# A change to a kernel

A Trainium2 kernel in Tile. Each change is traced through the code before it is run; then its result is given, and at the end why.

## The inputs

From the reference program:

~~~python
kernel_name = 'mk_gnn_ffn_d4_gnn_r16_cf23c2'
~~~

The reference program's inputs, by name, type and shape:

~~~text
x: float32 [625, 512]
src: int32 [10000]
dst: int32 [10000]
edge_weight: float32 [10000]
L0_gnn_W: float32 [512, 512]
L0_gnn_b: float32 [512]
L0_ffn_ln1_g: float32 [512]
L0_ffn_ln1_b: float32 [512]
L0_ffn_Wq: float32 [512, 512]
L0_ffn_bq: float32 [512]
L0_ffn_Wk: float32 [512, 512]
L0_ffn_bk: float32 [512]
L0_ffn_Wv: float32 [512, 512]
L0_ffn_bv: float32 [512]
L0_ffn_Wo: float32 [512, 512]
L0_ffn_bo: float32 [512]
L0_ffn_gate_W: float32 [512, 8]
L0_ffn_gate_b: float32 [8]
L0_ffn_W1: float32 [8, 512, 2048]
L0_ffn_b1: float32 [8, 2048]
L0_ffn_W2: float32 [8, 2048, 512]
L0_ffn_b2: float32 [8, 512]
L1_gnn_W: float32 [512, 512]
L1_gnn_b: float32 [512]
L1_ffn_ln_g: float32 [512]
L1_ffn_ln_b: float32 [512]
L1_ffn_wg_group: float32 [512, 4]
L1_ffn_wg_inner: float32 [4, 512, 8]
L1_ffn_W1: float32 [4, 8, 512, 128]
L1_ffn_b1: float32 [4, 8, 128]
L1_ffn_W2: float32 [4, 8, 128, 512]
L1_ffn_b2: float32 [4, 8, 512]
L1_ffn_gln_g: float32 [4, 512]
L1_ffn_gln_b: float32 [4, 512]
L2_gnn_gate_W: float32 [512, 4]
L2_gnn_gate_b: float32 [4]
L2_gnn_Wl: float32 [4, 2, 512, 512]
L2_gnn_bl: float32 [4, 2, 512]
L2_gnn_Wr: float32 [4, 2, 512, 512]
L2_ffn_W_ih: float32 [4, 2048, 512]
L2_ffn_W_hh: float32 [4, 2048, 512]
L2_ffn_b_ih: float32 [4, 2048]
L2_ffn_b_hh: float32 [4, 2048]
L2_ffn_W_sel: float32 [4, 1536]
L2_ffn_b_sel: float32 [4]
L3_gnn_W1: float32 [512, 1024]
L3_gnn_b1: float32 [1024]
L3_gnn_W2: float32 [1024, 512]
L3_gnn_b2: float32 [512]
L3_ffn_pos_w: float32 [512, 1, 3]
L3_ffn_pos_b: float32 [512]
L3_ffn_qkv_w: float32 [1536, 512]
L3_ffn_qkv_b: float32 [1536]
L3_ffn_wo_w: float32 [512, 512]
L3_ffn_wo_b: float32 [512]
~~~

## The kernel

This version passes the check below. Parts that the changes do not touch are left out, as marked.

~~~python
from contextlib import ExitStack
import concourse.bass as bass
import concourse.tile as tile
from concourse import mybir
from concourse.bass import ds
from concourse._compat import with_exitstack
F32 = mybir.dt.float32
F16 = mybir.dt.float16
BF16 = mybir.dt.bfloat16
I32 = mybir.dt.int32
U32 = mybir.dt.uint32
AF = mybir.ActivationFunctionType
# ... lines 13 to 15 left out
PSUM = bass.MemoryType.PSUM
DRAM = bass.MemoryType.DRAM
N, D, P, NT = 625, 512, 125, 5
KC = D // 128
HALVES = ((0, 313), (313, 312))
EDGES = 10000
EC = EDGES // P
EPS = 1e-5
NEG = -3.0e38
FAR = -1.0e30
HEADS = 8
# ... lines 27 to 31 left out
class Ctx:
    def __init__(self, tc, ins, out, stack):
# ... lines 34 to 37 left out
        self.dram = pool("scratch", 1, space=DRAM)
        self.stack, self.mid = stack, None
        self.open_mid("right")
        part = self.keep.tile([128, 1], F32, name="part")
        nc.gpsimd.iota(part, pattern=[[0, 1]], base=0, channel_multiplier=1,
                       allow_small_or_imprecise_dtypes=True)
        self.ident = self.keep.tile([128, 128], F32, name="ident")
        nc.vector.tensor_scalar(self.ident, self.iota[:, :128], part, None, op0=ALU.is_equal)
# ... lines 46 to 51 left out
    def open_mid(self, side):
# ... lines 53 to 56 left out
        self.small = pool("small", 2)
# ... lines 58 to 61 left out
    def weight(self, src, a):
        t = self.weights.tile([128, 2048], F32, name="w")
        v = t.rearrange("p (a b) -> p a b", a=a)
        self.nc.sync.dma_start(v, src)
        return v
    def row_bcast(self, pool, src, n, name, bufs=None):
        t = pool.tile([128, n], F32, name=name, **({"bufs": bufs} if bufs else {}))
        self.nc.scalar.dma_start(t, bass.AP(tensor=src.tensor, offset=src.offset, ap=[[0, 128], [1, n]]))
        return t
    def columns(self, pool, ps, src, n, name):
        rows = self.small.tile([128, 128], F32, name="rows")
        self.nc.scalar.dma_start(rows[:n], src)
        return self.flip(pool, ps, rows, n, name)
    def flip(self, pool, ps, rows, n, name):
        pt = ps.tile([128, 512], F32, name="pt")
        self.nc.tensor.transpose(pt[:, :n], rows[:n], self.ident[:n, :n])
        t = pool.tile([128, n], F32, name=name)
        self.nc.vector.tensor_copy(t, pt[:, :n])
        return t
    def rsqrt(self, out, v, shape):
        nc = self.nc
        s = self.small.tile(shape, F32, name="rs_s", tag=f"rs_s{shape[-1]}")
        nc.scalar.activation(s, v, AF.Sqrt)
        nc.vector.reciprocal(out, s)
        nc.vector.tensor_mul(s, out, out)
# ... lines 87 to 109 stand in the diff
            pt = ps.tile([128, 512], F32, name="pt")
            for k in range(KC):
                nc.tensor.transpose(pt[:, k * P:(k + 1) * P], src[:, t, k * 128:(k + 1) * 128],
                                    self.ident[:P, :P])
            self.copy(t, dst[:, :, t * P:(t + 1) * P], pt[:, :KC * P].rearrange("p (k n) -> p k n", k=KC))
    def copy(self, turn, dst, src):
        if turn % 2:
            self.nc.scalar.copy(dst, src)
        else:
            self.nc.vector.tensor_copy(dst, src)
    def top8(self, values, n, pool):
        nc = self.nc
        mx = pool.tile([P, n, 8], F32, name="top_v")
        at = pool.tile([P, n, 8], U32, name="top_i")
        for i in range(n):
            nc.vector.max(mx[:, i], values[:, i])
            nc.vector.max_index(at[:, i], mx[:, i], values[:, i])
        atf = pool.tile([P, n, 8], F32, name="top_f")
        nc.vector.tensor_copy(atf, at)
        return mx, atf
    def one_hot(self, out, atf, i, weight, n):
        nc = self.nc
        cols = self.iota[:P, None, :8].to_broadcast([P, n, 8])
        nc.vector.tensor_tensor(out, cols, atf[:, :, i:i + 1].to_broadcast([P, n, 8]), ALU.is_equal)
        nc.vector.tensor_tensor(out, out, weight.to_broadcast([P, n, 8]), ALU.mult)
# ... lines 135 to 142 left out
    def aggregate_T(self, ps, dst, m, h):
        for f in range(KC):
            for i, (n0, w) in enumerate(HALVES):
                pa = ps.tile([128, 512], F32, name="pa")
                for s in range(NT):
                    self.nc.tensor.matmul(pa[:, :w], h[:, s, f * 128:(f + 1) * 128], m[:, s, n0:n0 + w],
                                          start=s == 0, stop=s == NT - 1)
                self.copy(i, dst[:, f, n0:n0 + w], pa[:, :w])
    def linear(self, out, xT, t, w, start=True, stop=True):
        k_n = w.shape[1]
        for k in range(k_n):
            self.nc.tensor.matmul(out, xT[:, k, t * P:(t + 1) * P], w[:, k, :],
                                  start=start and k == 0, stop=stop and k == k_n - 1)
    def linear_T(self, out, xT, n0, w, wt, c, start=True, stop=True):
        k_n = wt.shape[1]
# ... lines 158 to 213 stand in the diff
    with ExitStack() as st:
        E = st.enter_context
        pool = E(tc.tile_pool(name="g", bufs=1))
        hot = E(tc.tile_pool(name="g_hot", bufs=4))
        pse = E(tc.tile_pool(name="g_ps", bufs=1, space=PSUM))
        ps = E(tc.tile_pool(name="g_ps2", bufs=1, space=PSUM))
        src = pool.tile([P, 2, EC], I32, name="edge_i")
        nc.sync.dma_start(src[:, 0], I["src"].rearrange("(p c) -> p c", p=P))
        nc.sync.dma_start(src[:, 1], I["dst"].rearrange("(p c) -> p c", p=P))
        ew = pool.tile([P, EC], F32, name="edge_w")
        nc.sync.dma_start(ew, I["edge_weight"].rearrange("(p c) -> p c", p=P))
        ef = pool.tile([P, 2, EC], F32, name="edge_f")
        nc.vector.tensor_copy(ef, src)
        iota = pool.tile([P, N], F16, name="iota16")
        nc.vector.tensor_copy(iota, C.iota[:P])
        part = pool.tile([P, 3, EC], F32, name="part")
        short = pool.tile([P, EC], BF16, name="short")
        for k in range(3):
            nc.vector.tensor_copy(short, ew)
            nc.vector.tensor_copy(part[:, k], short)
            if k < 2:
                nc.vector.tensor_sub(ew, ew, part[:, k])
        count = pool.tile([P, NT, N], F32, name="count")
        weighted = pool.tile([P, NT, N], F32, name="weighted")
        def edge_pass(dst, columns, between):
            wide = [pse.tile([P, W0], F32, name=f"wide{t}") for t in range(NT)]
            rest = [pse.tile([P, 4, 128], F32, name=f"rest{i}") for i in range(2)]
            for c in range(EC):
                hs = hot.tile([P, N], BF16, name="hot_src")
                nc.vector.tensor_scalar(hs, iota, ef[:, 0, c:c + 1], None, op0=ALU.is_equal)
                moving = columns(c)
                for t in range(NT):
                    for k, hd in enumerate(moving):
                        first, last = c == 0 and k == 0, c == EC - 1 and k == len(moving) - 1
                        nc.tensor.matmul(wide[t], hs[:, t * P:(t + 1) * P], hd[:, :W0], start=first, stop=last)
                        nc.tensor.matmul(rest[t // 4][:, t % 4, :W1], hs[:, t * P:(t + 1) * P], hd[:, W0:],
                                         start=first and t % 4 == 0, stop=last, skip_group_check=True)
                if between and c % 5 in (1, 3):
                    between.pop(0)()
            for t in range(NT):
                C.copy(t, dst[:, t, :W0], wide[t])
                C.copy(t + 1, dst[:, t, W0:], rest[t // 4][:, t % 4, :W1])
        def hot_dst(c, k=None):
            hd = hot.tile([P, N], BF16, name="hot_dst", tag=f"hot_dst{k}")
            if k is None:
                nc.vector.tensor_scalar(hd, iota, ef[:, 1, c:c + 1], None, op0=ALU.is_equal)
            else:
                nc.vector.tensor_scalar(hd, iota, ef[:, 1, c:c + 1], part[:, k, c:c + 1],
                                        op0=ALU.is_equal, op1=ALU.mult)
            return hd
        edge_pass(count, lambda c: [hot_dst(c)], [])
        T = lambda shape, name: pool.tile(shape, F32, name=name)
# ... lines 266 to 268 left out
        xn, h = T([P, NT, D], "xn"), T([P, NT, D], "h")
        xT = T([128, KC, N], "xT")
        w = C.weight(I["L0_gnn_WT"].rearrange("(k p) n -> p k n", p=128), KC)
        bias = C.row_bcast(pool, I["L0_gnn_b"], D, "bias")
        todo = []
        do = todo.append
# ... lines 275 to 278 left out
        def targets(n0, w_):
            pr = ps.tile([128, 512], F32, name="pt")
            for s in range(NT):
                nc.tensor.matmul(pr[:P, :w_], C.ones[:P, :P], count[:, s, n0:n0 + w_],
                                 start=s == 0, stop=s == NT - 1)
            nc.vector.tensor_copy(drow[:, n0:n0 + w_], pr[:P, :w_])
# ... lines 285 to 296 left out
        def source_row(t):
            if t == 0:
                nc.vector.tensor_mul(ssq, scol, scol)
            dg = C.small.tile([P, P], F32, name="junk")
            nc.vector.tensor_scalar(dg, C.ident[:P, :P], scol[:, t:t + 1], None, op0=ALU.mult)
            pr = ps.tile([128, 512], F32, name="pt")
# ... lines 303 to 307 left out
        def target_col():
            for t in range(NT):
                junk = C.small.tile([P, P], F32, name="junk")
                nc.vector.scalar_tensor_tensor(junk, C.ident[:P, :P], 1.0, trow[:, t * P:(t + 1) * P],
                                               op0=ALU.mult, op1=ALU.mult, accum_out=tcol[:, t:t + 1])
# ... lines 313 to 317 left out
        def turn(t):
            pt = ps.tile([128, 512], F32, name="pt")
            for k in range(KC):
                nc.tensor.transpose(pt[:, k * P:(k + 1) * P], xn[:, t, k * 128:(k + 1) * 128], C.ident[:P, :P])
            nc.scalar.copy(xT[:, :, t * P:(t + 1) * P], pt[:, :KC * P].rearrange("p (k n) -> p k n", k=KC))
        def hidden(t):
            ph = ps.tile([128, 512], F32, name="pt")
            C.linear(ph[:P], xT, t, w)
            nc.vector.tensor_add(h[:, t], ph[:P], bias[:P])
        def layer(t):
            po = ps.tile([128, 512], F32, name="pt")
            C.aggregate(po[:P], m0, t, h)
            nc.vector.scalar_tensor_tensor(C.x[:, t], po[:P], 0.0, C.x[:, t], op0=ALU.max, op1=ALU.add)
        each = lambda f: [do(lambda f=f, t=t: f(t)) for t in range(NT)]
        do(lambda: C.layernorm(xn, C.x))
# ... lines 333 to 338 left out
        do(lambda: [targets(n0, w_) for n0, w_ in HALVES])
# ... lines 340 to 349 left out
def L0_ffn(C):
    nc, tc, I = C.nc, C.tc, C.ins
    E8, FF = 8, 2048
    W = lambda name: I["L0_ffn_" + name]
    with ExitStack() as st:
        E = st.enter_context
        pool = E(tc.tile_pool(name="a", bufs=1))
        xn = pool.tile([P, NT, D], F32, name="xn")
        ring = E(tc.tile_pool(name="a_w", bufs=RING))
        parts = [(e, q, n) for e in range(E8) for q in range(4) for n in ("W1", "W2")]
        loaded = {}
        def load(upto):
            for key in parts[len(loaded):upto]:
                e, q, n = key
                src = W(n)[e, :, q * 512:(q + 1) * 512] if n == "W1" else W(n)[e, q * 512:(q + 1) * 512, :]
                w = ring.tile([128, KC, 512], F32, name="ring")
                nc.sync.dma_start(w, src.rearrange("(k p) n -> p k n", p=128))
                loaded[key] = w
        load(RING)
        C.layernorm(xn, C.x)
# ... lines 370 to 382 stand in the diff
                    for c in range(KC):
                        for n0, n in HALVES:
                            pq = ps.tile([128, 512], F32, name="pq")
                            C.linear_T(pq[:, :n], xT, n0, n, wt, c)
                            nc.scalar.activation(dst[:, c, n0:n0 + n], pq[:, :n], AF.Identity,
                                                 bias=col[:, c:c + 1])
                wt = C.weight(W("Wv").rearrange("(k p) n -> p k n", p=128), KC)
                bv = C.row_bcast(pool, W("bv"), D, "bias", 2)
                for t in range(NT):
# ... lines 392 to 409 stand in the diff
        most = pool.tile([1, 1], I32, name="most")
        with ExitStack() as st2:
            E2 = st2.enter_context
            rpool = E2(tc.tile_pool(name="a_r", bufs=1))
            R = lambda shape, name: rpool.tile(shape, F32, name=name)
            slots = R([P, E8 * SLOTS], "slots")
            nc.gpsimd.iota(slots, pattern=[[1, E8 * SLOTS]], base=0, channel_multiplier=0,
                           allow_small_or_imprecise_dtypes=True)
            place = R([128, E8], "place")
            nc.gpsimd.iota(place, pattern=[[SLOTS, E8]], base=0, channel_multiplier=1,
                           allow_small_or_imprecise_dtypes=True)
# ... lines 421 to 427 left out
            with tc.tile_pool(name="a_ps3", bufs=2, space=PSUM) as ps:
                C.feature_major(ps, tT, t_tok)
                gw = pool.tile([128, KC, E8], F32, name="gw")
                nc.scalar.dma_start(gw, W("gate_W").rearrange("(k p) e -> p k e", p=128))
                gb = C.row_bcast(pool, W("gate_b"), E8, "gb")
                pg = ps.tile([P, NT, E8], F32, name="pg", bufs=1)
                for t in range(NT):
                    C.linear(pg[:, t], tT, t, gw)
                pr = pool.tile([P, NT, E8], F32, name="probs")
                nc.vector.tensor_tensor(pr, pg, gb[:P, None, :].to_broadcast([P, NT, E8]), ALU.add)
                mx = pool.tile([P, NT], F32, name="gmax")
                nc.vector.reduce_max(mx, pr, axis=AX.X)
                nc.vector.tensor_tensor(pr, pr, mx[:, :, None].to_broadcast([P, NT, E8]), ALU.subtract)
                nc.scalar.activation(pr, pr, AF.Exp)
                nc.vector.reduce_sum(mx, pr, axis=AX.X)
                nc.vector.reciprocal(mx, mx)
                nc.vector.tensor_tensor(pr, pr, mx[:, :, None].to_broadcast([P, NT, E8]), ALU.mult)
# ... lines 445 to 447 left out
                nc.vector.tensor_tensor(oh, cols, tf[:, :, 0:1].to_broadcast([P, NT, E8]), ALU.is_equal)
# ... lines 449 to 457 left out
                nc.vector.tensor_scalar(late, rk, float(SLOTS), None, op0=ALU.is_ge)
                nc.vector.scalar_tensor_tensor(slot, tf[:, :, 0], float(SLOTS), rk, op0=ALU.mult, op1=ALU.add)
                nc.vector.scalar_tensor_tensor(slot, late, float(2 * E8 * SLOTS), slot, op0=ALU.mult, op1=ALU.add)
# ... lines 461 to 464 left out
                nc.vector.tensor_mul(mx, gv, late)
                nc.vector.tensor_tensor(sel, oh, mx[:, :, None].to_broadcast([P, NT, E8]), ALU.mult)
                for t in range(NT):
                    nc.vector.tensor_scalar(G[:, t], slots, slot[:, t:t + 1], None, op0=ALU.is_equal)
                for h in range(E8 * SLOTS // 512):
                    for k in range(KC):
                        pt = ps.tile([128, 512], F32, name="pt")
                        for t in range(NT):
                            nc.tensor.matmul(pt, t_tok[:, t, k * 128:(k + 1) * 128], G[:, t, h * 512:(h + 1) * 512],
                                             start=t == 0, stop=t == NT - 1)
                        C.copy(k, xg[:, k, h * 512:(h + 1) * 512], pt)
                for t in range(NT):
                    dg = C.small.tile([P, P], F32, name="junk")
                    nc.vector.tensor_scalar(dg, C.ident[:P, :P], slot[:, t:t + 1], None, op0=ALU.mult)
                    pt = ps.tile([128, 512], F32, name="pt")
                    nc.tensor.matmul(pt[:, :P], C.ones[:P], dg, start=True, stop=True)
                    nc.vector.tensor_copy(srow[:, t * P:(t + 1) * P], pt[:, :P])
                b1 = C.columns(pool, ps, W("b1").rearrange("e (c p) -> (e c) p", p=128), 128, "b1")
            work = E2(tc.tile_pool(name="a_work", bufs=2))
            ps_h = E2(tc.tile_pool(name="a_ps_h", bufs=2, space=PSUM))
            ps_y = E2(tc.tile_pool(name="a_ps_y", bufs=1, space=PSUM))
            ps_o = E2(tc.tile_pool(name="a_ps_o", bufs=1, space=PSUM))
            acc = [ps_o.tile([P, D], F32, name=f"eo{t}") for t in range(NT)]
            state = {}
# ... lines 489 to 501 left out
            def second(e, q):
                load(parts.index((e, q, "W2")) + 1 + RING)
                hid, w2 = state[e, q], loaded[e, q, "W2"]
                if q == 0:
                    state[e] = ps_y.tile([128, D], F32, name="y")
# ... lines 507 to 534 left out
def L0_late(C, pool, tT, sel):
    nc, tc = C.nc, C.tc
    E8 = 8
    W = lambda name: C.ins["L0_ffn_" + name]
    with ExitStack() as st:
        E = st.enter_context
        pool = E(tc.tile_pool(name="al", bufs=1))
        out = pool.tile([P, NT, D], F32, name="out")
        with tc.tile_pool(name="al_ps", bufs=2, space=PSUM) as ps:
# ... lines 544 to 546 left out
            for t in range(NT):
                pt = ps.tile([128, 512], F32, name="pt")
                nc.tensor.transpose(pt[:E8, :P], sel[:, t], C.ident[:P, :P])
                nc.vector.tensor_copy(selT[:, t], pt[:E8, :P])
                po = ps.tile([P, D], F32, name="po")
# ... lines 552 to 556 left out
        ps_o = E(tc.tile_pool(name="al_ps_o", bufs=1, space=PSUM))
        for e in range(E8):
            acc = [ps_o.tile([P, D], F32, name=f"eo{t}") for t in range(NT)]
            for q in range(4):
                w1 = C.weight(W("W1")[e, :, q * 512:(q + 1) * 512].rearrange("(k p) n -> p k n", p=128), KC)
                w2 = C.weight(W("W2")[e, q * 512:(q + 1) * 512, :].rearrange("(k p) n -> p k n", p=128), KC)
                for c in range(4):
                    f = q * 4 + c
                    hid = hid_pool.tile([128, N], F32, name="hid")
                    for n0, n in HALVES:
                        ph = ps_h.tile([128, 512], F32, name="ph")
                        C.linear_T(ph[:, :n], tT, n0, n, w1, c)
                        nc.scalar.activation(hid[:, n0:n0 + n], ph[:, :n], AF.Gelu_apprx_tanh,
                                             bias=b1[:, e * 16 + f:e * 16 + f + 1])
# ... lines 571 to 578 left out
def L1_gnn(C):
    nc, tc, I = C.nc, C.tc, C.ins
    with ExitStack() as st:
        E = st.enter_context
        pool = E(tc.tile_pool(name="b", bufs=1))
        ps = E(tc.tile_pool(name="b_ps", bufs=2, space=PSUM))
        m = C.load_graph(pool, "weighted")
        xn = pool.tile([P, NT, D], F32, name="xn")
# ... lines 587 to 590 left out
        bias = C.row_bcast(pool, I["L1_gnn_b"], D, "bias")
# ... lines 592 to 596 left out
        for t in range(NT):
            po = ps.tile([P, D], F32, name="ph")
# ... lines 599 to 603 left out
def L1_ffn(C):
    nc, tc, I = C.nc, C.tc, C.ins
    G, EX, NG = 4, 8, 5
    W = lambda name: I["L1_ffn_" + name]
    with ExitStack() as st:
        E = st.enter_context
# ... lines 610 to 617 left out
        with tc.tile_pool(name="c_ps", bufs=2, space=PSUM) as ps:
# ... lines 619 to 661 left out
        with tc.tile_pool(name="c_ps1", bufs=2, space=PSUM) as ps:
            for t in range(NT):
                pt = ps.tile([128, 512], F32, name="pt")
# ... lines 665 to 667 left out
            for t in range(NT):
                po = ps.tile([P, D], F32, name="po")
# ... lines 670 to 672 left out
        rows = E(tc.tile_pool(name="c_rows", bufs=2))
# ... lines 674 to 676 left out
        ps_o = E(tc.tile_pool(name="c_ps_o", bufs=1, space=PSUM))
        state = {}
        def first(g, ex):
# ... lines 680 to 687 left out
            src = gates[32 * g + ex:32 * g + ex + 1, :]
            nc.sync.dma_start(iw, bass.AP(tensor=src.tensor, offset=src.offset, ap=[[0, 128], [1, N]]))
            hid = hid_pool.tile([128, N], F32, name="hid")
            for n0, w in HALVES:
                ph = ps_h.tile([128, 512], F32, name="ph")
                C.linear_T(ph[:, :w], zT, n0, w, w1[:, ex % 4], 0)
                nc.scalar.activation(hid[:, n0:n0 + w], ph[:, :w], AF.Relu,
                                     bias=b1[:, g * EX + ex:g * EX + ex + 1])
                nc.vector.tensor_mul(hid[:, n0:n0 + w], hid[:, n0:n0 + w], iw[:, n0:n0 + w])
            state[g, ex] = hid, w2[:, ex % 4]
        def second(g, ex):
            hid, w2 = state[g, ex]
            if ex == 0:
                state[g] = [ps_o.tile([P, D], F32, name=f"acc{t}") for t in range(NT)]
# ... lines 702 to 708 left out
        def norm(g):
            gg = C.row_bcast(rows, W("gln_g")[g], D, "gln_g")
            moe = rows.tile([P, NT, D], F32, name="moe")
            st_ = C.small.tile([P, NT, 6], F32, name="ln_st")
            mv = C.small.tile([P, NT, 2], F32, name="ln_mv")
# ... lines 714 to 727 left out
        for i, step in enumerate(steps):
# ... lines 729 to 732 left out
def L2_gnn(C):
    nc, tc, I = C.nc, C.tc, C.ins
    EX = 4
    W = lambda name: I["L2_gnn_" + name]
    with ExitStack() as st:
        E = st.enter_context
        pool = E(tc.tile_pool(name="d", bufs=1))
        m = C.load_graph(pool, "mean")
        xn = pool.tile([P, NT, D], F32, name="xn")
# ... lines 742 to 744 left out
        with tc.tile_pool(name="d_ps", bufs=2, space=PSUM) as ps:
# ... lines 746 to 771 left out
        work = E(tc.tile_pool(name="d_work", bufs=2))
        ps_h = E(tc.tile_pool(name="d_ps_h", bufs=3, space=PSUM))
        ps_o = E(tc.tile_pool(name="d_ps_o", bufs=4, space=PSUM))
        for e in range(EX):
            wl, wr = (C.weight(W(n)[e, 0].rearrange("(k p) n -> p k n", p=128), KC) for n in ("Wl", "Wr"))
            hT = work.tile([128, KC, N], F32, name="hT")
            for c in range(KC):
                for n0, w in HALVES:
# ... lines 780 to 782 left out
                    nc.scalar.activation(hT[:, c, n0:n0 + w], ph[:, :w], AF.Relu,
                                         bias=bl[:, e * 8 + c:e * 8 + c + 1])
# ... lines 785 to 787 left out
            for t in range(NT):
                po = ps_o.tile([P, D], F32, name="po")
                C.linear(po, hT, t, wl)
                C.copy(t, hw[:, t], po)
            for t in range(NT):
                po = ps_o.tile([P, D], F32, name="po")
# ... lines 794 to 799 left out
def L2_ffn(C):
    nc, tc, I = C.nc, C.tc, C.ins
    S = 4
    W = lambda name: I["L2_ffn_" + name]
# ... lines 804 to 806 left out
    with ExitStack() as st:
        E = st.enter_context
        st1 = E(ExitStack())
        pool = st1.enter_context(tc.tile_pool(name="e", bufs=1))
        wo = [pool.tile([128, KC, D], F32, name="wo0")]
# ... lines 812 to 818 left out
        def split(raw, e, g):
            part = lambda i: wp[e][:, :, i, g]
# ... lines 821 to 824 left out
        with ExitStack() as st2:
            E2 = st2.enter_context
            p2 = E2(tc.tile_pool(name="e_in", bufs=1))
            ps = E2(tc.tile_pool(name="e_ps", bufs=2, space=PSUM))
            xT = p2.tile([128, KC, N], F32, name="xT")
            xn = p2.tile([P, NT, D], F32, name="xn", tag="gates", bufs=2)
# ... lines 831 to 843 left out
            pt = ps.tile([128, 512], F32, name="pt")
            for s in range(4):
                nc.tensor.transpose(pt[:, s * 16:s * 16 + 16], b[:, 0, s::4], C.ident[:16, :16])
            bias = p2.tile([128, 64], F32, name="bias")
# ... lines 848 to 851 left out
            src = W("b_sel")
            nc.scalar.dma_start(bsel[:, :S], bass.AP(tensor=src.tensor, offset=src.offset, ap=[[0, 128], [1, S]]))
            for t in range(NT):
                pt = ps.tile([128, 512], F32, name="pt")
# ... lines 856 to 890 left out
        with ExitStack() as st2:
            E2 = st2.enter_context
            pool = E2(tc.tile_pool(name="e2", bufs=1))
            wp.append(pool.tile([128, KC, 3, 3, D], BF16, name="wp3"))
            wo += [pool.tile([128, KC, D], F32, name=f"wo{e}") for e in range(1, S)]
            with tc.tile_pool(name="e_raw", bufs=2, side="right") as praw:
# ... lines 897 to 901 left out
            state = E2(tc.tile_pool(name="e_state", bufs=1))
            with tc.tile_pool(name="e_ps2", bufs=1, space=PSUM) as ps:
# ... lines 904 to 907 left out
        with tc.tile_pool(name="e_ps3", bufs=2, space=PSUM) as ps:
            for t in range(NT):
                pt = ps.tile([P, D], F32, name="pt")
# ... lines 911 to 914 left out
def recurrence(C, pool, ps, wp, wo, wsel, gx, xs, hist):
    nc, tc = C.nc, C.tc
    S = 4
# ... lines 918 to 933 left out
    po = ps.tile([128, 128], F32, name="po")
# ... lines 935 to 941 left out
    one = C.ones[0:1, 0:1]
# ... lines 943 to 955 left out
    with tc.tile_critical():
        with nc.Block() as block:
            @block.sync
            def _(sync):
# ... lines 960 to 964 left out
            def _(pe):
                with pe.Fori(0, N):
# ... lines 967 to 982 left out
                    def gates(e):
                        for s in range(KC):
                            for i in range(3):
# ... lines 986 to 989 left out
                                if s == i == 0:
                                    pe.sem_clear(every)
                                    pe.sem_inc(sem["st"])
# ... lines 993 to 1009 left out
            def _(act):
# ... lines 1011 to 1019 left out
            def _(dve):
                wait = lambda k: dve.wait_ge(sem[k], 1)
                for b in range(BLOCKS):
# ... lines 1023 to 1031 left out
                    with dve.Fori(0, STEPS) as u:
# ... lines 1033 to 1037 left out
                        dve.tensor_tensor(res, hT, hb[:, :, 0], ALU.subtract).then_inc(sem["r"])
                        dve.tensor_tensor(hb[:, :, GAP], hT, hb[:, :, 0], ALU.subtract).then_inc(sem["r"])
                        dve.wait_ge(sem["r"], 2)
                        dve.tensor_tensor(hb[:, :, 2 * GAP], res, hb[:, :, GAP], ALU.subtract).then_inc(sem["hb"])
                        wait("st").then_inc(sem["st"], -1)
# ... lines 1043 to 1054 left out
                        dve.transpose(col[:, 12:, :32], po.rearrange("p (r s) -> p s r", s=4)).then_inc(sem["to"])
                        wait("fig")
                        dve.tensor_tensor(prod, sfi, cg, ALU.mult).then_inc(sem["pr"])
                        wait("to")
                        dve.tensor_tensor(go, col[:, 12:, 0], col[:, 12:, 3 * GAP], ALU.add).then_inc(sem["ao"])
                        wait("pr")
                        dve.tensor_tensor(cg[:, 0], prod[:, 0], prod[:, 1], ALU.add).then_inc(sem["c"])
                        wait("so")
                        dve.tensor_tensor(wso, wsel[:, 0], so[:, :, None].to_broadcast([128, KC, 8]), ALU.mult
                                          ).then_inc(sem["ws"])
                        wait("th")
                        dve.tensor_tensor(hT, th, so, ALU.mult).then_inc(sem["h"])
# ... lines 1067 to 1075 left out
def L3_gnn(C):
    nc, tc, I = C.nc, C.tc, C.ins
    W = lambda name: I["L3_gnn_" + name]
    K2 = 8
    with ExitStack() as st:
        E = st.enter_context
        pool = E(tc.tile_pool(name="f", bufs=1))
        ps = E(tc.tile_pool(name="f_ps", bufs=2, space=PSUM))
        m = C.load_graph(pool, "sym")
        xn = pool.tile([P, NT, D], F32, name="xn")
        C.layernorm(xn, C.x)
        aT = pool.tile([128, KC, N], F32, name="aT")
        C.aggregate_T(ps, aT, m, xn)
        b1 = C.columns(pool, ps, W("b1").rearrange("(c p) -> c p", p=128), K2, "b1")
        b2 = C.row_bcast(pool, W("b2"), D, "b2")
        hT = pool.tile([128, K2, N], F32, name="hT")
        for j in range(2):
            w1 = C.weight(W("W1")[:, j * 512:(j + 1) * 512].rearrange("(k p) n -> p k n", p=128), KC)
            for c in range(4):
                for n0, w in HALVES:
                    ph = ps.tile([128, 512], F32, name="pa")
                    C.linear_T(ph[:, :w], aT, n0, w, w1, c)
                    nc.scalar.activation(hT[:, j * 4 + c, n0:n0 + w], ph[:, :w], AF.Relu,
                                         bias=b1[:, j * 4 + c:j * 4 + c + 1])
        w2 = [C.weight(W("W2")[j * 512:(j + 1) * 512, :].rearrange("(k p) n -> p k n", p=128), KC) for j in range(2)]
        hw = pool.tile([P, NT, D], F32, name="hw")
        for t in range(NT):
            po = ps.tile([P, D], F32, name="po")
            C.linear(po, hT[:, 0:4], t, w2[0], stop=False)
            C.linear(po, hT[:, 4:8], t, w2[1], start=False)
            C.copy(t, hw[:, t], po)
        for t in range(NT):
            po = ps.tile([P, D], F32, name="po")
            C.aggregate(po, m, t, hw)
            y = pool.tile([P, D], F32, name="y", bufs=2)
            nc.vector.tensor_add(y, po, b2[:P])
            nc.vector.scalar_tensor_tensor(C.x[:, t], y, 0.0, C.x[:, t], op0=ALU.max, op1=ALU.add)
def L3_ffn(C):
    nc, tc, I = C.nc, C.tc, C.ins
    W = lambda name: I["L3_ffn_" + name]
    with ExitStack() as st:
        E = st.enter_context
        pool = E(tc.tile_pool(name="h", bufs=1))
# ... lines 1119 to 1134 stand in the diff
                nc.vector.scalar_tensor_tensor(y[:, 1:], x[:, :N - 1], pw[:, k, 0:1], y[:, 1:],
# ... lines 1136 to 1142 stand in the diff
                for c in range(KC):
                    for n0, n in HALVES:
                        pq = ps.tile([128, 512], F32, name="pq")
                        C.linear_T(pq[:, :n], yT, n0, n, w, c)
                        nc.scalar.activation(dst[:, c, n0:n0 + n], pq[:, :n], AF.Identity,
                                             bias=col[:, j * 4 + c:j * 4 + c + 1])
            w = C.weight(W("qkv_wT")[:, 1024:1536].rearrange("(k p) n -> p k n", p=128), KC)
            bv = C.row_bcast(pool, W("qkv_b")[1024:1536], D, "bv")
            for t in range(NT):
# ... lines 1152 to 1175 stand in the diff
    put = lambda name, v: a.__setitem__(name, np.ascontiguousarray(v))
    def gates(name):
        v = a.pop(name)
        v = v.reshape(4, 4, D, *v.shape[2:])
        return np.stack([v[:, 0], v[:, 1], v[:, 3], v[:, 2]], axis=1).reshape(4, 4 * D, *v.shape[3:])
    put("L0_gnn_WT", a.pop("L0_gnn_W").T)
    put("L3_ffn_qkv_wT", a.pop("L3_ffn_qkv_w").T)
    put("L3_ffn_wo_wT", a.pop("L3_ffn_wo_w").T)
    put("L3_ffn_pos_w", a.pop("L3_ffn_pos_w").reshape(D, 3))
    put("L2_ffn_WihT", gates("L2_ffn_W_ih").transpose(0, 2, 1))
    put("L2_ffn_WhhT", gates("L2_ffn_W_hh").reshape(4, 4 * D, KC, 128).transpose(3, 0, 2, 1))
    put("L2_ffn_b_ih", gates("L2_ffn_b_ih").reshape(64, 128))
    put("L2_ffn_b_hh", gates("L2_ffn_b_hh").reshape(64, 128))
    w = a.pop("L2_ffn_W_sel").T
# ... lines 1190 to 1205 left out
~~~

## The check

Each version is built for the chip and then run in the instruction-level simulator with its race detector on. The run must end, and the outputs must be finite and agree with the reference within bounds. A version can fail by a data race, a semaphore race, a deadlock, NaN or inf, wrong values, a read of memory that it has not written, or a refusal by the build. The simulator fills memory that was never written with NaN and refuses most reads of bytes that still belong to an earlier tile. Tile gives a tile its slot at its first write; tiles of one tag take their slots in the order in which the code first writes them, while other ready work may be reordered; a deadlock over slots is found when the kernel is built.

## Change 1, to the kernel above

~~~diff
--- before.py
+++ after.py
@@ -87,23 +87,26 @@
         nc.vector.tensor_mul(s, s, v)
         nc.vector.tensor_scalar(s, s, -0.5, 1.5, op0=ALU.mult, op1=ALU.add)
         nc.vector.tensor_mul(out, out, s)
-    def layernorm(self, dst, src, g=None, b=None):
+    def layernorm(self, dst, src, g=None, b=None, st=None):
         nc = self.nc
-        st = self.small.tile([P, NT, 6], F32, name="ln_st")
         mv = self.small.tile([P, NT, 2], F32, name="ln_mv")
+        if st is None:
+            st = self.small.tile([P, NT, 6], F32, name="ln_st")
+            for t in range(NT):
+                nc.vector.bn_stats(st[:, t], src[:, t])
         for t in range(NT):
-            nc.vector.bn_stats(st[:, t], src[:, t])
             nc.vector.bn_aggr(mv[:, t], st[:, t])
         v = self.small.tile([P, NT], F32, name="ln_v")
         nc.vector.tensor_scalar_add(v, mv[:, :, 1], EPS)
         r = self.small.tile([P, NT], F32, name="ln_r")
         self.rsqrt(r, v, [P, NT])
         for t in range(NT):
-            nc.vector.tensor_scalar(dst[:, t], src[:, t], mv[:, t, 0:1], r[:, t:t + 1],
-                                    op0=ALU.subtract, op1=ALU.mult)
-            if g is not None:
-                nc.gpsimd.tensor_mul(dst[:, t], dst[:, t], g[:P])
-                nc.gpsimd.tensor_add(dst[:, t], dst[:, t], b[:P])
+            if g is None:
+                nc.vector.tensor_scalar(dst[:, t], src[:, t], mv[:, t, 0:1], r[:, t:t + 1],
+                                        op0=ALU.subtract, op1=ALU.mult)
+            else:
+                nc.vector.scalar_tensor_tensor(dst[:, t], src[:, t], mv[:, t, 0:1], g[:P], op0=ALU.subtract, op1=ALU.mult)
+                nc.vector.scalar_tensor_tensor(dst[:, t], dst[:, t], r[:, t:t + 1], b[:P], op0=ALU.mult, op1=ALU.add)
     def feature_major(self, ps, dst, src):
         nc = self.nc
         for t in range(NT):
@@ -158,56 +161,105 @@
         for k in range(k_n):
             self.nc.tensor.matmul(out, wt[:, k, c * 128:(c + 1) * 128], xT[:, k, n0:n0 + w],
                                   start=start and k == 0, stop=stop and k == k_n - 1)
-    def attention(self, qT, kT, v, oT, scale, topk):
+    def attention(self, qT, kT, v, scale, topk, finish):
         nc, tc = self.nc, self.tc
+        PAIRS = HEADS // 2
+        turns = [(t, c) for t in range(NT) for c in range(PAIRS)]
         with ExitStack() as st:
             E = st.enter_context
             work = E(tc.tile_pool(name="att", bufs=2))
-            stat = E(tc.tile_pool(name="att_stat", bufs=4))
-            ps_s = E(tc.tile_pool(name="att_ps_s", bufs=2, space=PSUM))
-            ps_t = E(tc.tile_pool(name="att_ps_t", bufs=1, space=PSUM))
-            ps_o = E(tc.tile_pool(name="att_ps_o", bufs=2, space=PSUM))
-            for h in range(HEADS):
-                c, r = h // 2, (h % 2) * 64
-                pT = work.tile([P, NT, N], F32, name="pT")
-                for t in range(NT):
-                    s = ps_s.tile([P, 1024], F32, name="s")
-                    for n0, w in ((0, 512), (512, N - 512)):
-                        nc.tensor.matmul(s[:, n0:n0 + w], qT[r:r + 64, c, t * P:(t + 1) * P],
-                                         kT[r:r + 64, c, n0:n0 + w], start=True, stop=True)
-                    m8 = stat.tile([P, 8], F32, name="m8")
-                    nc.vector.max(m8, s[:, :N])
-                    nm = stat.tile([P, 1], F32, name="nm")
-                    nc.vector.tensor_scalar_mul(nm, m8[:, 0:1], -scale)
-                    p = work.tile([P, N], F32, name="p")
-                    tot = stat.tile([P, 1], F32, name="tot")
-                    if topk:
-                        nc.scalar.activation(p, s[:, :N], AF.Exp, bias=nm, scale=scale)
-                        rest = work.tile([P, N], F32, name="rest")
-                        nc.vector.match_replace(rest, m8, s[:, :N], NEG)
-                        n8 = stat.tile([P, 8], F32, name="n8")
-                        nc.vector.max(n8, rest)
-                        nc.vector.match_replace(rest, n8, rest, NEG)
-                        nc.vector.scalar_tensor_tensor(p, rest, NEG, p, op0=ALU.is_equal, op1=ALU.mult,
-                                                       accum_out=tot)
+            stat = E(tc.tile_pool(name="att_stat", bufs=3))
+            ps = E(tc.tile_pool(name="att_ps", bufs=1, space=PSUM))
+            scores = ps.tile([P, 4, 640], F32, name="scores")
+            rest_o = ps.tile([128, 512], F32, name="rest_o")
+            o = rest_o[:, 256:256 + P]
+            state = {}
+            def qk(i):
+                t, c = turns[i]
+                cuts = []
+                for x in range(2):
+                    at = (i % 2 * 2 + x) * 640
+                    cut = 512 - at % 512
+                    cuts.append(((0, cut), (cut, N)))
+                for piece in range(2):
+                    for x in range(2):
+                        a, b = cuts[x][piece]
+                        nc.tensor.matmul(scores[:, i % 2 * 2 + x, a:b], qT[64 * x:64 * x + 64, c, t * P:(t + 1) * P],
+                                         kT[64 * x:64 * x + 64, c, a:b], start=True, stop=True)
+            def softmax(i):
+                sc = [scores[:, i % 2 * 2 + x, :N] for x in range(2)]
+                m8 = stat.tile([P, 2, 8], F32, name="m8")
+                nm = stat.tile([P, 2], F32, name="nm")
+                tot = stat.tile([P, 2], F32, name="tot")
+                rt = stat.tile([P, 2], F32, name="rt")
+                p = work.tile([P, 2, N], F32, name="p")
+                for x in range(2):
+                    nc.vector.max(m8[:, x], sc[x])
+                nc.vector.tensor_scalar_mul(nm, m8[:, :, 0], -scale)
+                for x in range(2):
+                    nc.scalar.activation(p[:, x], sc[x], AF.Exp, bias=nm[:, x:x + 1], scale=scale,
+                                         **({} if topk else {"accum_out": tot[:, x:x + 1]}))
+                if topk:
+                    n8 = stat.tile([P, 2, 8], F32, name="n8")
+                    rest = work.tile([P, 2, N], F32, name="rest")
+                    for x in range(2):
+                        nc.vector.match_replace(rest[:, x], m8[:, x], sc[x], NEG)
+                    for x in range(2):
+                        nc.vector.max(n8[:, x], rest[:, x])
+                    for x in range(2):
+                        nc.vector.match_replace(rest[:, x], n8[:, x], rest[:, x], NEG)
+                    for x in range(2):
+                        nc.vector.scalar_tensor_tensor(p[:, x], rest[:, x], NEG, p[:, x], op0=ALU.is_equal,
+                                                       op1=ALU.mult, accum_out=tot[:, x:x + 1])
+                nc.vector.reciprocal(rt, tot)
+                for x in range(2):
+                    if topk or x:
+                        nc.scalar.activation(p[:, x], p[:, x], AF.Copy, scale=rt[:, x:x + 1])
                     else:
-                        nc.scalar.activation(p, s[:, :N], AF.Exp, bias=nm, scale=scale, accum_out=tot)
-                    rt = stat.tile([P, 1], F32, name="rt")
-                    nc.vector.reciprocal(rt, tot)
-                    nc.gpsimd.tensor_scalar(p, p, rt, None, op0=ALU.mult)
-                    pt = ps_t.tile([P, 2, 512], F32, name="ptr")
+                        nc.vector.tensor_scalar(p[:, x], p[:, x], rt[:, x:x + 1], None, op0=ALU.mult)
+                state[i] = p
+            def transposes(i):
+                p = state[i]
+                pT = state[i] = work.tile([P, 2, NT, P], F32, name="pT")
+                for x in range(2):
+                    pt = ps.tile([P, 512], F32, name="ptr", bufs=2)
                     for k in range(NT):
-                        nc.tensor.transpose(pt[:, k // 4, (k % 4) * P:(k % 4 + 1) * P],
-                                            p[:, k * P:(k + 1) * P], self.ident[:P, :P])
-                    nc.scalar.copy(pT[:, 0:4, t * P:(t + 1) * P],
-                                   pt[:, 0, :4 * P].rearrange("p (k n) -> p k n", k=4))
-                    nc.vector.tensor_copy(pT[:, 4, t * P:(t + 1) * P], pt[:, 1, :P])
-                for i, (n0, w) in enumerate(HALVES):
-                    o = ps_o.tile([128, 512], F32, name="o")
-                    for k in range(NT):
-                        nc.tensor.matmul(o[r:r + 64, :w], v[:, k, h * 64:(h + 1) * 64], pT[:, k, n0:n0 + w],
+                        nc.tensor.transpose(pt[:, k * P:(k + 1) * P] if k < 4 else rest_o[:P, x * 128:x * 128 + P],
+                                            p[:, x, k * P:(k + 1) * P], self.ident[:P, :P])
+                    nc.scalar.copy(pT[:, x, :4], pt[:, :4 * P].rearrange("p (k n) -> p k n", k=4))
+                dst, src = pT[:, :, 4], rest_o[:P, :256].rearrange("p (x n) -> p x n", x=2)[:, :, :P]
+                if topk:
+                    nc.scalar.copy(dst, src)
+                else:
+                    nc.vector.tensor_copy(dst, src)
+            def pv(i):
+                t, c = turns[i]
+                pT = state.pop(i)
+                if c == 0:
+                    state["oT"] = work.tile([128, PAIRS, P], F32, name="oT")
+                oT = state["oT"]
+                for k in range(NT):
+                    for x in range(2):
+                        h = 2 * c + x
+                        nc.tensor.matmul(o[64 * x:64 * x + 64], v[:, k, h * 64:(h + 1) * 64], pT[:, x, k],
                                          start=k == 0, stop=k == NT - 1)
-                    self.copy(i, oT[r:r + 64, c, n0:n0 + w], o[r:r + 64, :w])
+                if topk:
+                    nc.scalar.copy(oT[:, c], o)
+                else:
+                    nc.vector.tensor_copy(oT[:, c], o)
+                if c == PAIRS - 1:
+                    finish(ps.tile([P, D], F32, name="ptr", bufs=2), t, oT)
+            n = len(turns)
+            qk(0)
+            for i in range(n + 2):
+                if i + 1 < n:
+                    qk(i + 1)
+                if 1 <= i <= n:
+                    transposes(i - 1)
+                if i >= 2:
+                    pv(i - 2)
+                if i < n:
+                    softmax(i)
 def graph_and_L0_gnn(C):
     nc, tc, I = C.nc, C.tc, C.ins
     W0, W1 = 512, N - 512
@@ -370,13 +422,15 @@
         t_tok = pool.tile([P, NT, D], F32, name="t_tok")
         with ExitStack() as st2:
             apool = st2.enter_context(tc.tile_pool(name="aa", bufs=1))
-            oT = apool.tile([128, KC, N], F32, name="oT")
             qT = apool.tile([128, KC, N], F32, name="qT")
             kT = apool.tile([128, KC, N], F32, name="kT")
             v = apool.tile([P, NT, D], F32, name="v")
             with tc.tile_pool(name="a_ps", bufs=2, space=PSUM) as ps:
                 xT = apool.tile([128, KC, N], F32, name="xT")
                 C.feature_major(ps, xT, xn)
+                bo = C.row_bcast(pool, W("bo"), D, "bias", 2)
+                for t in range(NT):
+                    nc.gpsimd.tensor_add(xn[:, t], xn[:, t], bo[:P])
                 for dst, w, b in ((qT, "Wq", "bq"), (kT, "Wk", "bk")):
                     wt = C.weight(W(w).rearrange("(k p) n -> p k n", p=128), KC)
                     col = C.columns(pool, ps, W(b).rearrange("(c p) -> c p", p=128), KC, "col_" + b)
@@ -392,18 +446,16 @@
                     pv = ps.tile([P, D], F32, name="pv")
                     C.linear(pv, xT, t, wt)
                     nc.vector.tensor_add(v[:, t], pv, bv[:P])
-            C.attention(qT, kT, v, oT, 1.0 / 8.0, False)
-            with tc.tile_pool(name="a_ps2", bufs=2, space=PSUM) as ps:
-                wt = C.weight(W("Wo").rearrange("(k p) n -> p k n", p=128), KC)
-                bo = C.row_bcast(pool, W("bo"), D, "bias", 2)
-                for t in range(NT):
-                    po = ps.tile([P, D], F32, name="po")
-                    C.linear(po, oT, t, wt)
-                    nc.gpsimd.tensor_add(xn[:, t], xn[:, t], bo[:P])
-                    nc.vector.tensor_add(xn[:, t], xn[:, t], po)
-                g = C.row_bcast(pool, W("ln1_g"), D, "ln_g")
-                b = C.row_bcast(pool, W("ln1_b"), D, "ln_b")
-                C.layernorm(t_tok, xn, g, b)
+            wt = C.weight(W("Wo").rearrange("(k p) n -> p k n", p=128), KC)
+            g = C.row_bcast(pool, W("ln1_g"), D, "ln_g")
+            b = C.row_bcast(pool, W("ln1_b"), D, "ln_b")
+            st_ = C.small.tile([P, NT, 6], F32, name="ln_st")
+            def finish(po, t, oT):
+                C.linear(po, oT, 0, wt)
+                nc.vector.tensor_add(xn[:, t], xn[:, t], po)
+                nc.vector.bn_stats(st_[:, t], xn[:, t])
+            C.attention(qT, kT, v, 1.0 / 8.0, False, finish)
+            C.layernorm(t_tok, xn, g, b, st_)
         tT = pool.tile([128, KC, N], F32, name="tT")
         sel = pool.tile([P, NT, E8], F32, name="sel")
         late = pool.tile([P, NT], F32, name="late")
@@ -1119,16 +1171,19 @@
         qT = pool.tile([128, KC, N], F32, name="qT")
         kT = pool.tile([128, KC, N], F32, name="kT")
         v = pool.tile([P, NT, D], F32, name="v")
-        oT = pool.tile([128, KC, N], F32, name="oT")
         with tc.tile_pool(name="h_ps", bufs=2, space=PSUM) as ps:
             xn = pool.tile([P, NT, D], F32, name="xn")
             C.layernorm(xn, C.x)
+            bo = C.row_bcast(pool, W("wo_b"), D, "bo")
+            for t in range(NT):
+                nc.gpsimd.tensor_add(C.x[:, t], C.x[:, t], bo[:P])
             xT = pool.tile([128, KC, N], F32, name="xT")
             C.feature_major(ps, xT, xn)
             pw = pool.tile([128, KC, 3], F32, name="pw")
             nc.scalar.dma_start(pw, W("pos_w").rearrange("(k p) c -> p k c", p=128))
             pb = C.columns(pool, ps, W("pos_b").rearrange("(k p) -> k p", p=128), KC, "pb")
             yT = pool.tile([128, KC, N], F32, name="yT")
+            nc.vector.tensor_scalar_add(pw[:, :, 1], pw[:, :, 1], 1.0)
             for k in range(KC):
                 y, x = yT[:, k], xT[:, k]
                 nc.vector.tensor_scalar(y, x, pw[:, k, 1:2], pb[:, k:k + 1], op0=ALU.mult, op1=ALU.add)
@@ -1136,7 +1191,6 @@
                                                op0=ALU.mult, op1=ALU.add)
                 nc.vector.scalar_tensor_tensor(y[:, :N - 1], x[:, 1:], pw[:, k, 2:3], y[:, :N - 1],
                                                op0=ALU.mult, op1=ALU.add)
-                nc.gpsimd.tensor_add(y, y, x)
             col = C.columns(pool, ps, W("qkv_b")[0:1024].rearrange("(c p) -> c p", p=128), 8, "col")
             for j, dst in enumerate((qT, kT)):
                 w = C.weight(W("qkv_wT")[:, j * 512:(j + 1) * 512].rearrange("(k p) n -> p k n", p=128), KC)
@@ -1152,24 +1206,19 @@
                 pv = ps.tile([P, D], F32, name="pv")
                 C.linear(pv, yT, t, w)
                 nc.vector.tensor_add(v[:, t], pv, bv[:P])
-        C.attention(qT, kT, v, oT, float(D) ** -0.5, True)
-        with tc.tile_pool(name="h_ps2", bufs=2, space=PSUM) as ps:
-            w = C.weight(W("wo_wT").rearrange("(k p) n -> p k n", p=128), KC)
-            bo = C.row_bcast(pool, W("wo_b"), D, "bo")
-            for t in range(NT):
-                po = ps.tile([P, D], F32, name="po")
-                C.linear(po, oT, t, w)
-                nc.gpsimd.tensor_add(C.x[:, t], C.x[:, t], bo[:P])
-                nc.vector.tensor_add(C.x[:, t], C.x[:, t], po)
+        w = C.weight(W("wo_wT").rearrange("(k p) n -> p k n", p=128), KC)
+        rows = C.out.rearrange("(t p) d -> t p d", p=P)
+        def finish(po, t, oT):
+            C.linear(po, oT, 0, w)
+            nc.vector.tensor_add(C.x[:, t], C.x[:, t], po)
+            nc.sync.dma_start(rows[t], C.x[:, t])
+        C.attention(qT, kT, v, float(D) ** -0.5, True, finish)
 PHASES = [graph_and_L0_gnn, L0_ffn, L1_gnn, L1_ffn, L2_gnn, L2_ffn, L3_gnn, L3_ffn]
 @with_exitstack
 def kernel_body(ctx: ExitStack, tc: tile.TileContext, ins, out: bass.AP):
     C = Ctx(tc, ins, out, ctx)
     for phase in PHASES:
         phase(C)
-    rows = out.rearrange("(t p) d -> t p d", p=P)
-    for t in range(NT):
-        tc.nc.sync.dma_start(rows[t], C.x[:, t])
 def laid_out(inputs):
     import numpy as np
     a = {k: np.asarray(v) for k, v in inputs.items()}
~~~

### Trace

1. The diff by hunk.
- `layernorm`: optional `st`; `bn_stats` only when `st is None`; the `g`/`b` path becomes two `scalar_tensor_tensor`.
- `attention`: 20 turns `(t, c)`, each two heads at partitions 0-63 and 64-127. One PSUM pool `att_ps` holds `scores` [125, 4, 640], `rest_o` [128, 512], tag `ptr` with `bufs=2`. SBUF tags `p`, `rest`, `pT`, `oT` (bufs 2), stats (bufs 3). New `finish` callback.
- `L0_ffn`: `oT` dropped; `bo` added to `xn` after `feature_major`; `finish` does `Wo`, the add and `bn_stats` into `st_`.
- `L3_ffn`: `bo` added to `C.x` early; `pw[:, :, 1] += 1` replaces `gpsimd.tensor_add(y, y, x)`; `finish` stores `rows[t]` through `C.out`.
- `kernel_body`: final stores removed.

2. PSUM space. `scores` is 4·640·4 = 10240 bytes, 5 banks. `rest_o` takes 1 and `ptr` 2. The total is 8 banks, 16384 bytes, exactly the limit. `a_ps` and `h_ps` close before `C.attention`. The old attention also used 2·2 + 2 + 2 = 8, so no other PSUM pool is open. It fits.

3. Does any score matmul cross a bank? `at = (i % 2 * 2 + x) * 640`, `cut = 512 - at % 512`:
- i even, x=0: at 0, cut 512: columns 0-511 (bank 0), 512-624 (bank 1).
- i even, x=1: at 640, cut 384: 640-1023 (bank 1), 1024-1264 (bank 2).
- i odd, x=0: at 1280, cut 256: 1280-1535 (bank 2), 1536-1904 (bank 3).
- i odd, x=1: at 1920, cut 128: 1920-2047 (bank 3), 2048-2544 (bank 4).
Every piece stays in one bank and is at most 512 wide. All use `start=True, stop=True`, so cleared bits lose nothing; columns 0 to 624 of each slot are written before `softmax` reads them.

4. Who writes the shared banks? The operands are `qT[64 * x:64 * x + 64, ...]` and `kT[64 * x:64 * x + 64, ...]`, so x=0 is the row tile at partition 0 and x=1 the row tile at partition 64. Order in `qk(0)`:
- piece 0, x=0: bank 0, row tile 0
- piece 0, x=1: bank 1, row tile 64
- piece 1, x=0: bank 1, row tile 0
- piece 1, x=1: bank 2, row tile 64
The second and third matmuls are adjacent, come from different row tiles, and both write bank 1 on partitions 0-124, all four quadrants. `qk(1)` follows at once at i=0: its first matmul writes bank 2 from row tile 0 right behind the row-tile-64 write of bank 2. Its middle pair repeats the pattern in bank 3.

5. Does anything order those pairs? Their columns are disjoint (640-1023 against 512-624), so no data dependency joins them. Inside one tile, Tile serializes same-bank accesses by two different engines, but gives two TensorE instructions queue order only. The Trainium skill, "TensorE: Matmul & The Clock Gate", states that matmuls start and end in program order but that matmuls on different row groups run concurrently, a few ns apart. The Trainium skill, "PSUM — Partial Sum Buffer", states that two TensorE writes from different row tiles of one tiling mode into one bank and quadrant collide and that software must synchronize them. The old code put each head's scores in its own `s` tile, and both pieces of a tile came from one row tile `r`. The new single `scores` tile removes that separation and `qk` adds no edge. This is an unordered bank conflict on the first `qk` call of `L0_ffn`, and on each of the 20 turns.

6. Cross-engine sharing. Bank 2 holds x=1 of even turns and x=0 of odd turns, so `qk(i + 1)` writes it while `softmax(i)` reads it. Both are in the tile `scores` and on different engines, which Tile serializes by bank. `qk(i + 1)` reuses the half that `softmax(i - 1)` read one trip earlier in code, a tracked write-after-read. `rest_o` is likewise one tile, one bank, ordered between PE and the copying engine.

7. Accumulation in `rest_o`. `o` is columns 256-380. In `pv`, x=0 writes partitions 0-63 and x=1 partitions 64-127: different quadrants, so the two `start=k == 0` matmuls clear separate regions. Both take operands from partition 0, one row tile. The `k == 4` transposes into columns 0-124 and 128-252 are issued in `transposes(i - 1)`, before the ten matmuls of `pv(i - 2)`, never between them. The groups stay intact. The copy of `rest_o[:P, :256]` view `[:, :, :P]` reads only those written columns.

8. Slots. `state[i]` is `p` after `softmax(i)` on trip i, becomes `pT` on trip i+1, and is popped on trip i+2. On trip i, `transposes(i - 1)` writes a `pT` while `pT` of i-2 awaits `pv(i - 2)`: two live, bufs 2. `p` of i-1 is consumed before `softmax(i)`. Each `ptr` tile, including the one handed to `finish` (2048 bytes), is read directly after its writes. Last trips: i=20 runs `transposes(19)`, `pv(18)`; i=21 runs `pv(19)`, c=3, `finish` for t=4. No slot cycle forms.

9. `finish` arithmetic. `C.linear(po, oT, 0, wt)` reads `oT[:, k, 0:125]` for k=0..3, each written by `pv` at c=k, heads 2k and 2k+1 on the same partitions as before. `st_` takes the tag `ln_st` (bufs 2); with `st` passed, `layernorm` allocates no other, and all five `st_[:, t]` are written before `bn_aggr`.

10. Moved adds. `((x - mean) * g) * r + b` equals the old result up to rounding. `xn += bo` comes after `feature_major` has read `xn`; `C.x += bo` comes after `layernorm(xn, C.x)`. Tag `bias` has two slots for `bo` and `bv`. `(pw1 + 1) * x` supplies the removed `+ x`, and the increment precedes the loop.

11. Operands and the rest. No GpSimd op touches PSUM; each VectorE op has at most one PSUM input. `AF.Copy` with `scale=rt[:, x:x + 1]` is an ACTIVATE with a per-partition scale. Whether `Ctx` sets `out` as `C.out` lies in lines 34 to 37, left out. SBUF changes are small: the 10000-byte `oT` goes, `p` grows.

12. Weighing. Space, bank bounds, accumulation, slots and values close. The one fault is steps 4 and 5: adjacent matmuls from row tiles 0 and 64 writing bank 1 in even turns and bank 3 in odd turns, with no wait, in the code order of every `qk` call, and bank 2 between `qk(0)` and `qk(1)`. It is met in `L0_ffn` before any output exists. The forecast is a PSUM bank conflict reported as a data race.

Verdict before the run: it fails with a data race (chance of passing: 27 in 100).

### Result

The version failed with a data race.

~~~text
PsumBankConflict: PSUM bank conflict (core 0): PE WRITE(scores_4807) and the earlier PE WRITE(scores_4807) both use PSUM bank 1, partitions 0-31, and nothing orders them: the earlier instruction is PE instruction #6588 and engine PE is only synchronized with PE instructions through #6586. PSUM collision: two Tensor Engine matmuls from different row tiles (stationary operands at SBUF partitions 64 and 0, tiling mode 64x128) write the same PSUM bank quadrant (partitions 0-124 and 0-124) without ordering. The PE array runs different row tiles of one tiling mode concurrently; on trn2 this is NRT error 1004 (PSUM_COLLISION) at 4 or more fp32 columns per matmul and silently wrong sums at 1-2 columns.
Prior Instruction I-4810 :  PE Matmult out=[dt.float32@scores_4807_set+640:[[2560, 125], [1, 384]]] in=[dt.float32@kT_4601_set+160000:[[2500, 64], [1, 384]], dt.float32@qT_4600_set+160000:[[2500, 64], [1, 125]]] start_tensor_calc=True stop_tensor_calc=True tile_size=(64, 128) tile_position=(64, 0) 
Current Instruction I-4811 :  PE Matmult out=[dt.float32@scores_4807_set+512:[[2560, 125], [1, 113]]] in=[dt.float32@kT_4601_set+512:[[2500, 64], [1, 113]], dt.float32@qT_4600_set:[[2500, 64], [1, 125]]] start_tensor_calc=True stop_tensor_calc=True tile_size=(64, 128) tile_position=(0, 0) 
~~~

## Trying a fix

Steps 4 and 5 found it. I-4810 is the row-tile-64 write of `scores` at +640, 384 columns; I-4811 is the row-tile-0 write at +512, 113 columns. Both use bank 1, unordered. Separate banks per `x` remove every such pair, bank 2's and bank 3's included.

~~~diff
--- before.py
+++ after.py
@@ -171,5 +171,5 @@
             stat = E(tc.tile_pool(name="att_stat", bufs=3))
             ps = E(tc.tile_pool(name="att_ps", bufs=1, space=PSUM))
-            scores = ps.tile([P, 4, 640], F32, name="scores")
+            scores = ps.tile([P, 2, 1536], F32, name="scores")
             rest_o = ps.tile([128, 512], F32, name="rest_o")
             o = rest_o[:, 256:256 + P]
@@ -179,5 +179,5 @@
                 cuts = []
                 for x in range(2):
-                    at = (i % 2 * 2 + x) * 640
+                    at = i % 2 * 640
                     cut = 512 - at % 512
                     cuts.append(((0, cut), (cut, N)))
@@ -185,8 +185,8 @@
                     for x in range(2):
                         a, b = cuts[x][piece]
-                        nc.tensor.matmul(scores[:, i % 2 * 2 + x, a:b], qT[64 * x:64 * x + 64, c, t * P:(t + 1) * P],
+                        nc.tensor.matmul(scores[:, x, at + a:at + b], qT[64 * x:64 * x + 64, c, t * P:(t + 1) * P],
                                          kT[64 * x:64 * x + 64, c, a:b], start=True, stop=True)
             def softmax(i):
-                sc = [scores[:, i % 2 * 2 + x, :N] for x in range(2)]
+                sc = [scores[:, x, i % 2 * 640:i % 2 * 640 + N] for x in range(2)]
                 m8 = stat.tile([P, 2, 8], F32, name="m8")
                 nm = stat.tile([P, 2], F32, name="nm")
@@ -223,5 +223,5 @@
                 pT = state[i] = work.tile([P, 2, NT, P], F32, name="pT")
                 for x in range(2):
-                    pt = ps.tile([P, 512], F32, name="ptr", bufs=2)
+                    pt = ps.tile([P, 512], F32, name="ptr", bufs=1)
                     for k in range(NT):
                         nc.tensor.transpose(pt[:, k * P:(k + 1) * P] if k < 4 else rest_o[:P, x * 128:x * 128 + P],
@@ -249,5 +249,5 @@
                     nc.vector.tensor_copy(oT[:, c], o)
                 if c == PAIRS - 1:
-                    finish(ps.tile([P, D], F32, name="ptr", bufs=2), t, oT)
+                    finish(ps.tile([P, D], F32, name="ptr", bufs=1), t, oT)
             n = len(turns)
             qk(0)
~~~

Each `x` now owns three banks, so row tiles 0 and 64 never share one. Even turns write 0-511 and 512-624, odd turns 640-1023 and 1024-1264, each piece inside one bank. PSUM is 6 + 1 + 1 = 8 banks, paid for by one `ptr` slot. Every `ptr` tile is read before the next is written, so no slot cycle is expected. The main risk is a later fault that the early stop hid. Chance of passing: 84 in 100.

The patched version passed the check.

The run confirms the cure: `scores[:, x, at + a:at + b]` keeps row tiles 0 and 64 in separate banks, and the outputs agree with the reference (the patched version was not run on a chip). It gives up the second `ptr` slot, hence the overlap of one `ptr` tile's writes with the copy of the tile before. Even and odd turns now share a middle bank for both heads. No hunk of change 1 was tested alone.

## Why change 1 failed

The two writes are both TensorE's, so Tile gives them queue order only, and queue order does not keep different row tiles of one tiling mode apart. The rule is in the Trainium skill, "PSUM — Partial Sum Buffer": software must order writes from different row tiles of one tiling mode into one bank and quadrant. Before the change, each `s` tile was written from one row tile `r` only, and two live tiles never share a bank. A chip would be harmed: at these widths both the message and the skill page give error 1004.

The trace in hindsight. Steps 4 and 5 decided it, and both hold.

The failing version already built, which settles the 8-bank total of step 2, the slots of step 8 and `C.out` in step 11, which rested on left-out lines. Its message names no phase; `L0_ffn` is likely. The conflicts in banks 2 and 3 were not reported, and the patched version drops that layout. The patched version ran to the end with outputs within bounds, so step 7's accumulation groups and the values of steps 9 and 10 held in that run, with one `ptr` slot instead of two.

To carry over. When a change packs the outputs of matmuls whose operands start at different partitions (0 and 64 here) into one PSUM tile, map each output's columns to 512-column fp32 banks. Check that no bank and quadrant is written by two row tiles of one tiling mode without a wait or an explicit drain between them, even where the columns are disjoint.
